# A change to a kernel

A Trainium2 kernel in Tile for eight cores. Each change is traced through the code before it is run; then its result is given, and at the end why.

## The inputs

The reference program's inputs, by name, type and shape, before any split over the cores:

~~~text
x: bfloat16 [2, 2048, 512]
ctx_1024: bfloat16 [2, 77, 512]
cond_1024: bfloat16 [2, 512]
L0_xcond_Wq: bfloat16 [512, 512]
L0_xcond_bq: bfloat16 [512]
L0_xcond_Wkv: bfloat16 [512, 1024]
L0_xcond_bkv: bfloat16 [1024]
L0_xcond_Wp: bfloat16 [512, 512]
L0_xcond_bp: bfloat16 [512]
L0_xcond_Wss_q: bfloat16 [512, 1024]
L0_xcond_bss_q: bfloat16 [1024]
L0_xcond_Wss_kv: bfloat16 [512, 1024]
L0_xcond_bss_kv: bfloat16 [1024]
L1_xcond_ada_w: bfloat16 [512, 3072]
L1_xcond_ada_b: bfloat16 [3072]
L1_xcond_qkv_w: bfloat16 [512, 1536]
L1_xcond_qkv_b: bfloat16 [1536]
L1_xcond_self_o_w: bfloat16 [512, 512]
L1_xcond_self_o_b: bfloat16 [512]
L1_xcond_norm2_g: bfloat16 [512]
L1_xcond_norm2_b: bfloat16 [512]
L1_xcond_q_w: bfloat16 [512, 512]
L1_xcond_q_b: bfloat16 [512]
L1_xcond_kv_w: bfloat16 [512, 1024]
L1_xcond_kv_b: bfloat16 [1024]
L1_xcond_cross_o_w: bfloat16 [512, 512]
L1_xcond_cross_o_b: bfloat16 [512]
L1_xcond_mlp_w1: bfloat16 [512, 2048]
L1_xcond_mlp_b1: bfloat16 [2048]
L1_xcond_mlp_w2: bfloat16 [2048, 512]
L1_xcond_mlp_b2: bfloat16 [512]
~~~

## The kernel

This version passes the check below. Parts that the changes do not touch are left out, as marked.

~~~python
from contextlib import ExitStack
import concourse.bass as bass
import concourse.tile as tile
from concourse import mybir
from concourse.masks import make_identity
BF = mybir.dt.bfloat16
F32 = mybir.dt.float32
AF = mybir.ActivationFunctionType
ALU = mybir.AluOpType
AX = mybir.AxisListType
GROUPS = [list(range(8))]
INV = 32 ** -0.5
ALL = ("core_a", "core_b", "hbm")
VEC_ROWS = [
    ("L0_xcond_bss_q", 8),
    ("L0_xcond_bss_kv", 8),
    ("L1_xcond_ada_b", 24),
    ("L0_xcond_bq", 4),
    ("L0_xcond_bkv", 8),
    ("L1_xcond_qkv_b", 12),
    ("L1_xcond_norm2_g", 4),
    ("L1_xcond_norm2_b", 4),
# ... lines 23 to 26 left out
def input_shard_spec():
    return {
        "x": (None, ALL, None),
        "L0_xcond_Wss_q": (None, ALL),
        "L0_xcond_Wss_kv": (None, ALL),
        "L1_xcond_ada_w": (None, ALL),
    }
def kernel(tc, ins, outs):
    with ExitStack() as ctx:
        build(tc, ins, outs, ctx)
def build(tc, ins, outs, ctx):
    nc = tc.nc
    out = outs[0]
    I = {k.replace("L0_xcond_", "a_").replace("L1_xcond_", "b_"): v for k, v in ins.items()}
    def pool(name, bufs=1, **kw):
        return ctx.enter_context(tc.tile_pool(name=name, bufs=bufs, **kw))
    const = pool("const")
    small = pool("small", bufs=8)
    work = pool("work", bufs=2)
    ppool = pool("ppool", bufs=4)
    opool = pool("opool", bufs=2)
    arena = pool("arena")
    KB = 1024
    SPLIT = 35 * KB
    lo, hi = [0], [SPLIT]
    def at(cursor, shape, dtype, name, bufs=1):
        n = 1
        for d in shape[1:]:
            n *= d
        n *= 2 if dtype == BF else 4
        n = (n + 31) // 32 * 32
        off = cursor[0]
        cursor[0] += n * bufs
        assert cursor is not lo or cursor[0] <= SPLIT, (name, cursor[0])
        def make():
            return arena.tile(shape, dtype, offset=off, tag=name, name=name, bufs=bufs)
        return make
    def order(later, first, sync=False):
        cls = mybir.DependencyClass.Sync if sync else mybir.DependencyClass.NoSync
        tc.add_manual_dep(
            getattr(later, "ins", later),
            getattr(first, "ins", first).name,
            mybir.DependencyInfo(cls, mybir.DependencyReason.DATA),
            reason="issue order",
        )
        return later
    pre0 = const.tile([128, 1], F32, name="pre0")
    first = nc.vector.memset(pre0[:], 0.0)
    ident = const.tile([128, 128], BF, name="ident")
    make_identity(nc, ident[:])
    kb_t, v33_t = {}, {}
    for name in "ab":
# ... lines 79 to 82 left out
        else:
            kb_t[name] = const.tile([128, 4, 2, 308], BF, name="Kblk_b")
            v33_t[name] = const.tile([128, 2, 16, 33], BF, name="v33_b")
            order(nc.vector.memset(kb_t[name][:], 0.0), first)
        order(nc.vector.memset(v33_t[name][:, :, :, 32:33], 1.0), first)
    headmask = const.tile([128, 4], F32, name="headmask")
    nc.vector.memset(headmask[:], 0.0)
    for hh in range(4):
        nc.vector.memset(headmask[32 * hh : 32 * hh + 32, hh : hh + 1], 1.0)
    def load_w(name, cursor=None, after=None):
        w = I[name]
        shape = [128, w.shape[0] // 128, w.shape[1]]
        t = at(cursor, shape, BF, f"w_{name}")() if cursor else const.tile(shape, BF, name=f"w_{name}")
        ld = nc.sync.dma_start(out=t[:], in_=w[:, :].rearrange("(k p) n -> p k n", p=128))
        if after is not None:
            order(ld, after, sync=True)
        return t
    ones_mat = const.tile([128, 128], BF, name="ones_mat")
    nc.vector.memset(ones_mat[:], 1.0)
    vb = at(lo, [128, 3, 512], BF, "vb")()
    vb_self = const.tile([128, 512], BF, name="vb_self")
    nc.vector.memset(vb_self[:], 0.0)
    nc.vector.memset(vb[:], 0.0)
    vb_row = {"a": 0, "b": 1, "proj": 2}
    cst = const.tile([8, 128], BF, name="cst")
    nc.scalar.dma_start(out=cst[:], in_=ins["cond_1024"][:, :].rearrange("b (k p) -> (b k) p", p=128))
    nc.scalar.activation(pre0[:], pre0[:], AF.Tanh)
    x_sb = at(lo, [128, 4, 512], BF, "x_sb")()
    ctx_sb = const.tile([128, 2, 512], BF, name="ctx_sb")
    wss_q = load_w("a_Wss_q", lo)
    wss_kv = load_w("a_Wss_kv", lo)
    adaw = load_w("b_ada_w", lo)
    x_load = []
    for b in range(2):
        x_load.append(
            lambda b=b: nc.sync.dma_start(
                out=x_sb[:, 2 * b : 2 * b + 2, :], in_=ins["x"][b].rearrange("(w t) c -> t w c", t=128)
            )
        )
        if b == 0:
            x_load[0]()
            nc.sync.dma_start(out=ctx_sb[:77, :, :], in_=ins["ctx_1024"][:, :, :].rearrange("b t c -> t b c"))
    nrows = sum(n for _, n in VEC_ROWS)
    st = at(lo, [128, 128], BF, "st")()
    offs = {}
    o = 0
    for i, (name, n) in enumerate(VEC_ROWS):
        eng = nc.scalar if i < 4 else nc.gpsimd
        eng.dma_start(out=st[o : o + n, :], in_=ins[name][:].rearrange("(n p) -> n p", p=128))
        offs[name.replace("L0_xcond_", "a_").replace("L1_xcond_", "b_")] = o
        o += n
    neghalf = const.tile([128, 4], F32, name="neghalf")
    nc.gpsimd.memset(neghalf[:], -0.5)
    psum_a = tc.tile_pool(name="psA", bufs=8, space=bass.MemoryType.PSUM)
    psA = psum_a.__enter__()
    pe_us = [0.0]
    def mm(o_, lhsT, rhs, **kw):
        n = 1
        for d in rhs.shape[1:]:
            n *= d
        pe_us[0] += max(n, 52) / 1950
        return nc.tensor.matmul(o_, lhsT=lhsT, rhs=rhs, **kw)
    def transpose(o_, i_):
        n = i_.shape[0]
        pe_us[0] += 128 / 1950
        nc.tensor.transpose(o_, i_, ident[:n, :n])
    pe_order = tc.manual_schedule(engines={mybir.EngineType.PE})
    pe_order.__enter__()
    def keep_warm(pp, n, tag="g"):
        ps = pp.tile([128, 512], F32, tag=tag, name="warm")
        for _ in range(n):
            mm(
                ps[:], lhsT=ident[:], rhs=kb_t["b"][:].rearrange("p c b t -> p (c b t)")[:, 0:512], start=True, stop=True
            )
    cps = psA.tile([128, 8], BF, tag="g", name="cps0")
    transpose(cps[:], cst[:, :])
    th = const.tile([128, 8], F32, name="th")
    sT = const.tile([128, 2, 4], BF, name="sT")
    nc.scalar.activation(th[:], cps[:], AF.Tanh, scale=0.5)
    silu2 = nc.vector.scalar_tensor_tensor(
        out=sT[:].rearrange("p b k -> p (b k)"), in0=th[:], scalar=1.0, in1=cps[:], op0=ALU.add, op1=ALU.mult
    )
    mps = psA.tile([128, 5, 2], F32, tag="g", name="mps")
    for j in range(5):
        w, c0 = ((wss_q, 0), (wss_kv, 0), (adaw, 0), (adaw, 1), (adaw, 2))[j]
        for k in range(4):
            mm(
                mps[:, j, :], lhsT=w[:, k, 128 * c0 : 128 * c0 + 128], rhs=sT[:, :, k], start=k == 0, stop=k == 3
            )
    mymod = const.tile([128, 10], F32, name="mymod")
    nc.scalar.activation(mymod[:], mps[:].rearrange("p j b -> p (j b)"), AF.Copy, scale=0.5)
    evmod = const.tile([128, 8, 10], F32, name="evmod")
# ... lines 175 to 178 left out
        cc.wait_inc(recv, inc, acquire=[evmod[:]])
    for i, (name, c0) in enumerate((("a_bkv", 512), ("b_kv_b", 512), ("b_qkv_b", 1024), ("a_bp", 0))):
        ld = nc.sync.dma_start(out=vb_self[0:1, :] if i == 2 else vb[0:1, i - (i > 2), :], in_=I[name][c0 : c0 + 512].rearrange("(o n) -> o n", o=1))
        order(ld, sent, sync=True)
    wq = load_w("a_Wq", hi, after=sent)
    wkv = at(lo, [128, 4, 1024], BF, "w_a_Wkv")()
    for h in range(2):
# ... lines 186 to 188 left out
        )
        order(ld, sent, sync=True)
    wp = load_w("a_Wp", hi, after=sent)
    def bcast(name, cursor=None):
        t = at(cursor, [128, 512], BF, f"bc_{name}")() if cursor else const.tile([128, 512], BF, name=f"bc_{name}")
        order(nc.sync.dma_start(out=t[:], in_=I[name][:].partition_broadcast(128)), sent, sync=True)
        return t
    bp_bc = bcast("a_bp", lo)
    order(x_load[1](), sent, sync=True)
    every_q = [const.tile([128, 8, 256], BF, name=f"every_q{b}") for b in range(2)]
    every_k = [const.tile([128, 2, 8, 256], BF, name=f"every_k{b}") for b in range(2)]
# ... lines 200 to 202 left out
    qkvw_in = I["b_qkv_w"][:, :].rearrange("(k p) n -> p k n", p=128)
    order(nc.sync.dma_start(out=wqk_in, in_=qkvw_in[:, :, 0:1024]), sent, sync=True)
    order(nc.sync.dma_start(out=wv[:], in_=qkvw_in[:, :, 1024:1536]), sent, sync=True)
    ow = load_w("b_self_o_w", after=sent)
    kvw = load_w("b_kv_w", after=sent)
# ... lines 208 to 212 left out
    keep_warm(psA, 5)
    vps = psA.tile([128, 128], BF, tag="g", name="vps")
    transpose(vps[:, :nrows], st[:nrows, :])
    vecs = const.tile([128, nrows], F32, name="vecs")
    nc.vector.tensor_copy(vecs[:], vps[:, :nrows])
    def col(name, i=0, n=1):
        return vecs[:, offs[name] + i : offs[name] + i + n]
    qkb = const.tile([128, 8], F32, name="qkb")
    for qk in range(2):
        for s2 in range(2):
            i0 = offs["b_qkv_b"] + 4 * qk
            nc.gpsimd.tensor_copy(
                qkb[64 * qk : 64 * qk + 64, :].rearrange("p (c s) -> p s c", s=2)[:, s2, :],
                vecs[64 * s2 : 64 * s2 + 64, i0 : i0 + 4],
            )
    mb = const.tile([128, 8, 5], F32, name="mb")
    ob = offs["a_bss_q"]
    nc.vector.tensor_copy(mb[:, :, 0:2], vecs[:, ob : ob + 16].rearrange("p (j r) -> p r j", j=2))
    nc.vector.tensor_copy(mb[:, :, 2:5], vecs[:, ob + 16 : ob + 40].rearrange("p (r j) -> p r j", j=3))
    nc.vector.tensor_scalar_add(mb[:, 0:4, 0:2], mb[:, 0:4, 0:2], 1.0)
    ada_scale = mb[:].rearrange("p (h x) j -> p h (x j)", h=2)[:, :, 8:16].rearrange("p h (y z) -> p h y z", z=4)
    mb_done = nc.vector.tensor_scalar_add(ada_scale[:, :, :, 0:2], ada_scale[:, :, :, 0:2], 1.0)
    M = const.tile([128, 8, 5, 2], F32, name="M")
    nc.vector.tensor_tensor(
        M[:],
        evmod[:].rearrange("p r (j b) -> p r j b", b=2),
        mb[:].unsqueeze(3).to_broadcast([128, 8, 5, 2]),
        ALU.add,
    )
    Mb = const.tile([128, 8, 5, 2], BF, name="Mb")
    nc.vector.tensor_copy(Mb[:], M[:])
    mod_q = lambda c, b: M[:, c, 0, b : b + 1]
    mod_kv = lambda c, b: M[:, c, 1, b : b + 1]
    ada = lambda c, b: M[:, c // 3, 2 + c % 3, b : b + 1]
    stats_after = [silu2]
    last_rs, last_ve, sent_o = [None], [None], []
    def stats(xin, mv, n):
        s6 = small.tile([128, 6], F32, tag="s6", name="s6")
        order(nc.vector.bn_stats(s6[:n, :], xin), stats_after[0])
        nc.vector.bn_aggr(mv, s6[:n, :])
    def rstd(mv, n, m, eps):
        ve = small.tile([128, 4], F32, tag="ve", name="ve")
        last_ve[0] = nc.vector.tensor_scalar_add(ve[:n, :m], mv[:n, :m, 1], eps)
        rs = small.tile([128, 4], F32, tag="rs", name="rs")
        last_rs[0] = nc.gpsimd.tensor_tensor(rs[:n, :m], ve[:n, :m], neghalf[:n, :m], ALU.pow)
        if sent_o:
            order(last_rs[0], sent_o[-1])
        return rs
    def layernorm(xin, n, eps, tag):
        mv = small.tile([128, 4, 2], F32, tag="mv", name="mv")
        stats(xin, mv[:n, 0, :], n)
        rs = rstd(mv, n, 1, eps)
        xn = work.tile([128, 512], BF, tag="xn_" + tag, name="xn", bufs=1)
        scaled = nc.vector.tensor_scalar(
            out=xn[:n, :], in0=xin, scalar1=mv[:n, 0, 0:1], scalar2=rs[:n, 0:1], op0=ALU.subtract, op1=ALU.mult
        )
        if n < 128:
            order(scaled, mb_done)
        return xn
    xn_mk = at(hi, [128, 512], BF, "xn", bufs=4)
    def ln_pair(xs, eps, act):
        mv = small.tile([128, 4, 2], F32, tag="mv4", name="mv4")
        for w in range(2):
            stats(xs(w), mv[:, w, :], 128)
        rs = rstd(mv, 128, 2, eps)
        nm = small.tile([128, 4], F32, tag="nm", name="nm")
        nc.vector.scalar_tensor_tensor(
            out=nm[:, 0:2], in0=mv[:, 0:2, 0], scalar=-1.0, in1=rs[:, 0:2], op0=ALU.mult, op1=ALU.mult
        )
        res = []
        for w in range(2):
            xn = xn_mk()
            if w and act:
                nc.scalar.activation(xn[:], xs(w), AF.Identity, bias=nm[:, w : w + 1], scale=rs[:, w : w + 1])
            else:
                nc.vector.tensor_scalar(
                    out=xn[:], in0=xs(w), scalar1=rs[:, w : w + 1], scalar2=nm[:, w : w + 1], op0=ALU.mult, op1=ALU.add
                )
            res.append(xn)
        return res
    def pair_T(xn, pp, act, between=None):
        if act:
            pss = [pp.tile([128, 2, 2, 128], BF, tag="g", name="pairT") for _ in range(2)]
        else:
            whole = pp.tile([128, 4, 2, 128], BF, tag="g", name="pairT")
            pss = [whole[:, 0:2, :, :], whole[:, 2:4, :, :]]
        for w in range(2):
            for c in range(4):
                transpose(pss[c // 2][:, c % 2, w, :], xn[w][:, c * 128 : (c + 1) * 128])
            if w == 0 and between:
                between()
        return pss
    def pair_modulate(dst, pss, scale, shift, act):
        for c in range(4):
            src = pss[c // 2][:, c % 2, :, :].rearrange("p w t -> p (w t)")
            if c >= 2 and act:
                nc.scalar.activation(dst(c), src, AF.Identity, bias=shift(c), scale=scale(c))
            else:
                nc.vector.tensor_scalar(
                    out=dst(c), in0=src, scalar1=scale(c), scalar2=shift(c), op0=ALU.mult, op1=ALU.add
                )
    def to_channels(xn, ps_pool, act=False, scale=None, shift=None, tag="", dst=None):
        hT = dst or work.tile([128, 4, 128], BF, tag="hT" + tag, name="hT", bufs=1)
        n = 2 if act else 4
        for c0 in range(0, 4, n):
            ps = ps_pool.tile([128, n, 128], BF, tag="g", name="tps")
            for c in range(n):
                transpose(ps[:, c, :], xn[:, (c0 + c) * 128 : (c0 + c + 1) * 128])
            if scale is None:
                (nc.scalar.copy if c0 and act != "v" else nc.vector.tensor_copy)(hT[:, c0 : c0 + n, :], ps[:])
                continue
            for c in range(n):
                k = c0 + c
                if c0:
                    nc.scalar.activation(hT[:, k, :], ps[:, c, :], AF.Identity, bias=shift(k), scale=scale(k))
                else:
                    nc.vector.tensor_scalar(
                        out=hT[:, k, :], in0=ps[:, c, :], scalar1=scale(k), scalar2=shift(k), op0=ALU.mult, op1=ALU.add
                    )
        return hT
    def ctx_T(src_tok, cT, pp, mod=None, cp=None):
        for b in range(2):
            ps = pp.tile([128, 4, 128], BF, tag="g", name="cps")
            for c in range(4):
                transpose(ps[:, c, :77], src_tok[b][:77, c * 128 : (c + 1) * 128])
            if mod is None:
                (cp or nc.vector.tensor_copy)(cT[:, :, b, :], ps[:, :, :77])
            else:
                for c in range(4):
# ... lines 342 to 345 left out
                    else:
                        nc.vector.tensor_scalar(
# ... lines 348 to 351 left out
                            op0=ALU.mult,
                            op1=ALU.add,
                        )
        return cT
    def ctx_k(cT, w, kbias, name, pp):
        kb = kb_t[name]
        def fill(c, b, ps):
            nc.vector.scalar_tensor_tensor(
                out=kb[:, c, b, :].rearrange("p (h t) -> p h t", h=4),
                in0=ps[:, b, :].unsqueeze(1).to_broadcast([128, 4, 77]),
                scalar=vecs[:, offs[kbias] + c : offs[kbias] + c + 1],
                in1=headmask[:].unsqueeze(2).to_broadcast([128, 4, 77]),
                op0=ALU.add,
                op1=ALU.mult,
            )
        for c in range(4):
            ps = pp.tile([128, 2, 77], F32, tag="g", name="kps")
# ... lines 369 to 375 left out
    def ctx_kT(cT, w, pp):
        for c in range(4):
            ps = pp.tile([128, 2, 77], F32, tag="g", name="kps")
# ... lines 379 to 382 left out
            nc.vector.scalar_tensor_tensor(
# ... lines 384 to 386 left out
                in1=headmask[:].unsqueeze(2).to_broadcast([128, 4, 77]),
                op0=ALU.add,
                op1=ALU.mult,
            )
            nc.scalar.activation(kT_a1[:, c, :], ps[:, 1, :], AF.Identity, bias=col("a_bkv", c))
    def value_bias(ps, name, n=128, **kw):
        mm(ps, lhsT=ones_mat[:, :n], rhs=vb_self[:] if name == 'self' else vb[:, vb_row[name], :], **kw)
    def ctx_v(cT, w, name, pp, act, batches=(0, 1)):
        v33 = v33_t[name]
        for b in batches:
            ps = pp.tile([128, 512], F32, tag="g", name="vps2")
            value_bias(ps[:77, :], name, 77, start=True, stop=False)
            for k in range(4):
                mm(
                    ps[:77, :], lhsT=cT[:, k, b, :], rhs=w[:, k, 512:1024], start=False, stop=k == 3
                )
            cp = nc.scalar.copy if act else nc.vector.tensor_copy
            cp(v33[:77, b, :, 0:32], ps[:77, :].rearrange("p (h d) -> p h d", d=32))
            yield
    def softmax(qT, kb, b, pp, act=False):
        ss = work.tile([128, 16, 77], BF, tag="ss", name="ss")
        P = work.tile([128, 16, 77], BF, tag="P", name="P")
        for c in range(4):
            sp = pp.tile([128, 4, 77], F32, tag="g", name="sps")
# ... lines 411 to 413 left out
            mx = small.tile([128, 4], F32, tag="mx", name="mx")
            nc.vector.tensor_reduce(mx[:], sp[:], AX.X, ALU.max)
            if act and c % 2:
                nmx = small.tile([128, 4], F32, tag="nmx", name="nmx")
# ... lines 418 to 420 left out
                        P[:, 4 * c + h, :], sp[:, h, :], AF.Exp, scale=INV, bias=nmx[:, h : h + 1]
                    )
            else:
                nc.vector.tensor_tensor(
                    ss[:, 4 * c : 4 * c + 4, :], sp[:], mx[:].unsqueeze(2).to_broadcast([128, 4, 77]), ALU.subtract
                )
                if act:
                    nc.scalar.activation(P[:, 4 * c : 4 * c + 4, :], ss[:, 4 * c : 4 * c + 4, :], AF.Exp, scale=INV)
                elif c % 2:
                    nc.scalar.activation(
                        P[:, 4 * c - 4 : 4 * c + 4, :], ss[:, 4 * c - 4 : 4 * c + 4, :], AF.Exp, scale=INV
                    )
            if c % 2:
                yield 2
        return P
    def softmax_T(qT, kb, b, pp, wide=False):
        PT = work.tile([128, 16, 128], BF, tag="PT", name="PT")
        n = 2 if wide else 1
        for c0 in range(0, 4, n):
            sps = pp.tile([128, n, 4, 128], F32, tag="g", name="sps")
            for c in range(c0, c0 + n):
                sp = sps[:, c - c0, :, :]
                for h in range(4):
                    mm(sp[:77, h, :], lhsT=kb[:, c, b, 77 * h : 77 * h + 77], rhs=qT(c), start=True, stop=True)
            for c in range(c0, c0 + n):
                nc.scalar.activation(PT[:77, 4 * c : 4 * c + 4, :], sps[:77, c - c0, :, :], AF.Exp, scale=INV)
            yield 1, 0.65 if c0 == 2 else 0.0
        return PT
    def p_transposed(P, pp, act):
        PT = work.tile([128, 16, 128], BF, tag="PT", name="PT")
        yield
        for half in range(2):
            tp = pp.tile([128, 8, 128], BF, tag="g", name="ptps")
            for h in range(8):
                transpose(tp[:77, h, :], P[:, 8 * half + h, :])
            cp = nc.scalar.copy if act is True or (act == "half" and half) else nc.vector.tensor_copy
            cp(PT[:77, 8 * half : 8 * half + 8, :], tp[:77, :, :])
            yield
        return PT
    def apply_v(PT, v33, b, pp, keep=None):
        O = work.tile([128, 16, 32], BF, tag="O", name="O")
        for half in range(2):
            op = pp.tile([128, 8, 33], F32, tag="g", name="ops")
            for h in range(8):
                mm(
                    op[:, h, :],
                    lhsT=PT[:77, 8 * half + h, :],
                    rhs=v33[:77, b, 8 * half + h, :],
                    start=True,
                    stop=True,
                )
            rl = small.tile([128, 8], F32, tag="rl", name="rl")[:] if keep is None else keep(half)
            nc.vector.reciprocal(rl, op[:, :, 32])
            nc.vector.tensor_tensor(
                O[:, 8 * half : 8 * half + 8, :], op[:, :, 0:32], rl.unsqueeze(2).to_broadcast([128, 8, 32]), ALU.mult
            )
            if half == 0:
                yield 1, 0.8
        return O
    def proj(lT, w, pp, ps=None):
        fresh = ps is None
        ps = pp.tile([128, 512], F32, tag="g", name="pps") if fresh else ps
        for k in range(4):
            mm(ps[:], lhsT=lT(k), rhs=w[:, k, :], start=fresh and k == 0, stop=k == 3)
            if k == 1:
                yield 0, 0.0
        return ps
    def run(gen):
        while True:
            try:
                next(gen)
            except StopIteration as e:
                return e.value
    x1 = const.tile([128, 4, 512], F32, name="x1")
    every_v = const.tile([128, 2, 8, 132], BF, name="every_v")
    hTb_mk = [at(c, [128, 4, 256], BF, f"hTb{i}") for i, c in ((0, lo), (1, hi))]
    qTb_mk = [at(c, [128, 4, 256], BF, f"qTb{i}") for i, c in ((0, lo), (1, hi))]
    mine_qk_mk = [at(c, [128, 8, 256], BF, f"mine_qk{i}") for i, c in ((0, lo), (1, hi))]
    mine_v_mk = [at(c, [128, 8, 2, 2, 33], BF, f"mine_v{i}") for i, c in ((0, lo), (1, hi))]
    hTall_mk = [at(c, [128, 4, 256], BF, f"hTall{i}") for i, c in ((0, lo), (1, hi))]
    cT0_mk = at(lo, [128, 4, 2, 77], BF, "cT_a")
    keep_warm(psA, 5)
    xns = [ln_pair(lambda w: x_sb[:, w, :], 1e-5, True)]
    stats_after[0] = last_ve[0]
    cn = [layernorm(ctx_sb[:77, b, :], 77, 1e-5, f"_{b}") for b in range(2)]
    hTb, qTb, mine_v = {}, {}, {}
    def modulate0(b, pp, act):
        hTb[b] = hTb_mk[b]()
        pair_modulate(
            lambda c: hTb[b][:, c, :], pair_T(xns[b], pp, act), lambda c: mod_q(c, b), lambda c: mod_q(4 + c, b), act
        )
    def qproj0(b, pp, act):
        qT = qTb[b] = qTb_mk[b]()
        for cp in range(2):
            ps = pp.tile([128, 2, 256], F32, tag="g", name="qps")
# ... lines 516 to 527 left out
            else:
                nc.vector.tensor_tensor(
                    qT[:, c : c + 2, :], ps[:], col("a_bq", c, 2).unsqueeze(2).to_broadcast([128, 2, 256]), ALU.add
                )
            yield
    def alltoall(whole, *pairs):
        with tc.collective(replica_groups=GROUPS, shared_outs=whole, sems=1) as cc:
            (recv,) = cc.sems
            inc = 0
            for dst, src in pairs:
                inc += cc.remote_dma_broadcast_einops(dst, src, remote_sem=recv, rearrange="R p S c -> S p R c")
            cc.wait_inc(recv, inc, acquire=whole)
            return cc.last_trigger
    xn1, sent_v = [], {}
    def ln_tile(xin, eps, act):
        mv = small.tile([128, 4, 2], F32, tag="mv", name="mv")
        stats(xin, mv[:, 0, :], 128)
        rs = rstd(mv, 128, 1, eps)
        xn = xn_mk()
        if act:
            nm = small.tile([128, 4], F32, tag="nm", name="nm")
            nc.vector.scalar_tensor_tensor(
                out=nm[:, 0:1], in0=mv[:, 0, 0:1], scalar=-1.0, in1=rs[:, 0:1], op0=ALU.mult, op1=ALU.mult
            )
            ln_last.append(nc.scalar.activation(xn[:], xin, AF.Identity, bias=nm[:, 0:1], scale=rs[:, 0:1]))
            order(ln_last[0], last_ve[0])
        else:
            ln_last.append(
                nc.vector.tensor_scalar(
                    out=xn[:], in0=xin, scalar1=mv[:, 0, 0:1], scalar2=rs[:, 0:1], op0=ALU.subtract, op1=ALU.mult
                )
            )
        return xn
    ln_last = []
    cT1 = const.tile([128, 4, 2, 77], BF, name="cT_b")
    cross = []
    def take_cross():
        while cross:
            yield
        cross.append(True)
    def block0(b, pp, act):
# ... lines 569 to 578 left out
        if act:
            for w in range(2):
                ps = pp.tile([128, 512], F32, tag="g", name="x1ps")
# ... lines 582 to 584 left out
            for c in range(4):
                nc.gpsimd.tensor_tensor(
                    kb_t["a"][:, c, 1, :].rearrange("p (h t) -> p h t", h=4),
                    kT_a1[:, c, :].unsqueeze(1).to_broadcast([128, 4, 77]),
# ... lines 589 to 591 left out
            for t in (2, 3):
                nc.gpsimd.tensor_tensor(x1[:, t, :], x_sb[:, t, :], bp_bc[:], ALU.add)
            nc.gpsimd.memset(every_k[1][:], 0.0)
        for w in range(2):
            PTs.append((yield from p_transposed(Ps[w], pp, "half" if act else False)))
# ... lines 597 to 604 left out
        OT = arena_OT[b]()
# ... lines 606 to 613 left out
        for w in range(2):
            t = 2 * b + w
            ps = yield from proj(
                lambda k: OT[:, k, 128 * w : 128 * w + 128], wp, pp, x1ps[w] if act else None
            )
            if act:
                xn1.append(ln_tile(ps[:], 1e-6, w))
            else:
                nc.vector.tensor_tensor(x1[:, t, :], ps[:], x1[:, t, :], ALU.add)
            yield
        xn = xn1 if act else ln_pair(lambda w: x1[:, 2 * b + w, :], 1e-6, act)
# ... lines 625 to 631 left out
        for w in range(len(x1ps)):
            order(nc.scalar.copy(x1[:, w, :], x1ps[w][:]), ln_last[1])
        yield
        yield
# ... lines 636 to 638 left out
        for rp in range(4):
            ps = pp.tile([128, 2, 256], F32, tag="g", name="qkps")
# ... lines 641 to 655 left out
            else:
                stats_after[0] = nc.vector.tensor_tensor(
                    mine[:, r : r + 2, :], ps[:], qkb[:, r : r + 2].unsqueeze(2).to_broadcast([128, 2, 256]), ALU.add
                )
            yield
# ... lines 661 to 666 left out
        for w in range(2):
            ps = pp.tile([128, 512], F32, tag="g", name="vps3")
# ... lines 669 to 677 left out
    nc.vector.memset(every_q[0][64:128, :, :], 0.0)
    order(nc.gpsimd.memset(every_k[0][:], 0.0), last_rs[0])
    for b in range(2):
        mine_v[b] = mine_v_mk[b]()
        order(nc.gpsimd.memset(mine_v[b][:, :, :, :, 32:33], 1.0), last_rs[0])
    order(nc.gpsimd.memset(every_q[1][64:128, :, :], 0.0), last_rs[0])
    for k in range(4):
        nc.gpsimd.tensor_copy(
            wqk[:, k, :].rearrange("p (r q c) -> p q r c", q=2, c=64),
            wqk_in[:, k, :].rearrange("p (q r c) -> p q r c", q=2, c=64),
# ... lines 688 to 691 left out
    run(block0(0, psA, True))
    pe_order.__exit__(None, None, None)
    psum_a.__exit__(None, None, None)
    def psum(name, bufs):
        return ctx.enter_context(
            tc.tile_pool(name=name, bufs=bufs, space=bass.MemoryType.PSUM, reuse_waits="tile")
        )
# ... lines 699 to 705 left out
    PW = {}
# ... lines 707 to 720 left out
    W = {}
    def load_mlp():
        W[1] = w1_mk()
        for k in range(4):
            ld = nc.sync.dma_start(out=W[1][:, k, :], in_=I["b_mlp_w1"][128 * k : 128 * k + 128, :])
            order(ld, sent_v[0], sync=True)
            yield 2
        while not b1_done:
            yield
        w2 = w2_mk()
        for k in range(4):
# ... lines 732 to 734 left out
            )
            order(ld, sent_v[1], sync=True)
            yield 3
        yield 4
        W[2] = w2
    ows, g_half, gb2 = [], [], []
    def gate_rows(ps, c0, b):
        for c in range(4):
            mm(
                ps[:, 128 * c : 128 * c + 128],
                lhsT=Mb[:, (c0 + c) // 3, 2 + (c0 + c) % 3, b : b + 1].to_broadcast([128, 128]),
                rhs=ident[:],
                start=True,
                stop=True,
            )
    def prep():
        for b in range(2):
            ps = ps_g.tile([128, 512], F32, tag="g", name="gps")
            gate_rows(ps, 8, b)
            g = const.tile([128, 512], BF, name=f"gmsa{b}")
            nc.vector.tensor_copy(g[:], ps[:])
            dst = ow if b else const.tile([128, 4, 512], BF, name="ow0")
            nc.gpsimd.tensor_tensor(dst[:], ow[:], g[:].unsqueeze(1).to_broadcast([128, 4, 512]), ALU.mult)
            ows.append(dst)
            gr = const.tile([128, 512], BF, name=f"gr{b}")
# ... lines 760 to 766 left out
        for b in range(2):
            ps = ps_g.tile([128, 512], F32, tag="g", name="gps")
            gate_rows(ps, 20, b)
            g = const.tile([128, 512], BF, name=f"ghalf{b}")
            nc.vector.tensor_scalar_mul(g[:], ps[:], 0.5)
            g_half.append(g)
            t2 = const.tile([128, 512], F32, name=f"gb2{b}")
# ... lines 774 to 779 left out
    def block0_b1():
        yield
        xns.append(ln_pair(lambda w: x_sb[:, 2 + w, :], 1e-5, False))
        modulate0(1, ps_g, False)
        yield
        yield from block0(1, ps_g, False)
        b1_done.append(True)
    def gelu_tanh(gT, ps, mg):
        h = PW["gh"]()
        nc.vector.tensor_tensor(
            h[:], ps[:], col("b_mlp_b1", 4 * mg, 4).unsqueeze(2).to_broadcast([128, 4, 128]), ALU.add
        )
        z = PW["gs"]()
        nc.vector.tensor_mul(z[:], h[:], h[:])
        nc.vector.scalar_tensor_tensor(
            out=z[:], in0=z[:], scalar=1.0 / 0.044715, in1=h[:], op0=ALU.add, op1=ALU.mult
        )
        return [
            lambda: order(
                nc.scalar.activation(z[:], z[:], AF.Tanh, scale=0.7978845608028654 * 0.044715), last_exp[0]
            ),
            lambda: nc.vector.scalar_tensor_tensor(
                out=gT[:, 4 * mg : 4 * mg + 4, :], in0=z[:], scalar=1.0, in1=h[:], op0=ALU.add, op1=ALU.mult
            ),
        ]
# ... lines 805 to 820 left out
    def wait(units, us):
        yield units, us
    def post(t, orecv, tail, safe=False):
        b = t // 2
        pp = ps_sc if tail else ps_g
        tag = f"_{t % 2}"
        yield from wait(5, 2.4)
        while not prep_done:
            yield
        OT = to_channels(orecv[:].rearrange("p r c -> p (r c)"), pp, "v" if last_post else False, tag=tag)
        yield from wait(2, 0.55)
        ps = yield from proj(lambda k: OT[:, k, :], ows[b], pp)
        x2 = PW["x2"]()
        nc.vector.tensor_tensor(x2[:], ps[:], x1[:, t, :], ALU.add)
        xn = layernorm(x2[:], 128, 1e-6, tag)
        xp2 = PW["xb"]()
        order(nc.gpsimd.tensor_tensor(xp2[:], x2[:], co_bc[:], ALU.add), last_rs[0])
        yield from wait(4, 3.3)
        hT = to_channels(
# ... lines 840 to 842 left out
        qT = work.tile([128, 4, 128], BF, tag="qT" + tag, name="qT", bufs=1)
        n = 2 if last_post else 4
        for c0 in range(0, 4, n):
            ps = pp.tile([128, n, 128], F32, tag="g", name="qps")
            for c in range(n):
                for k in range(4):
                    mm(
                        ps[:, c, :],
                        lhsT=q2w[:, k, (c0 + c) * 128 : (c0 + c + 1) * 128],
                        rhs=hT[:, k, :],
                        start=k == 0,
                        stop=k == 3,
                    )
                if c == 1 and not last_post:
                    yield 0, 0.0
            if c0:
                for c in range(n):
                    nc.scalar.activation(qT[:, c0 + c, :], ps[:, c, :], AF.Identity, bias=col("b_q_b", c0 + c))
            else:
                nc.vector.tensor_tensor(
                    qT[:, 0:n, :], ps[:], col("b_q_b", 0, n).unsqueeze(2).to_broadcast([128, n, 128]), ALU.add
                )
        yield from wait(1, 0.2)
        yield from take_cross()
        while tail and gelu_early and len(tasks) > 1:
            yield
        if safe:
            P = yield from softmax(lambda c: qT[:, c, :], kb_t["b"], b, pp, True)
            PT = yield from p_transposed(P, pp, False)
            O = yield from apply_v(PT, v33_t["b"], b, pp)
        else:
            PT = yield from softmax_T(lambda c: qT[:, c, :], kb_t["b"], b, pp, tail)
            if tail:
                pre = small.tile([128, 1], F32, tag="ve", name="pre")
                nc.scalar.activation(pre[:77, :], PT[:77, 15, 127:128], AF.Gelu_apprx_tanh)
                gelu_on.append(True)
            O = yield from apply_v(
                PT, v33_t["b"], b, pp, lambda half: recips[:, 64 + 16 * t + 8 * half : 72 + 16 * t + 8 * half]
            )
        yield from wait(1, 0.85)
        OT = to_channels(O[:].rearrange("p h d -> p (h d)"), pp, bool(last_post), tag=tag)
        cross.clear()
        if tail and not safe:
            f = send_flags()
            add_task(f, "flags")
            advance(f)
        yield from wait(2, 0.55)
        ps = yield from proj(lambda k: OT[:, k, :], cow, pp)
        x3 = PW["x3"]()
        nc.vector.tensor_tensor(x3[:], ps[:], xp2[:], ALU.add)
        xn = layernorm(x3[:], 128, 1e-6, tag)
        xp3 = PW["xb"]()
        order(nc.gpsimd.tensor_tensor(xp3[:], x3[:], gb2[b][:], ALU.add), last_rs[0])
        if tail and not safe:
            all_clear.append(True)
            for f in held2:
                f()
        yield from wait(4, 3.3)
        hT = to_channels(
            xn, pp, bool(last_post), lambda c: ada(16 + c, b), lambda c: ada(12 + c, b), dst=PW["hm"]()
        )
        if t < 3:
            prio[t] = 2
        yield from wait(2, 0.9)
        while not b1_done:
            yield
        while t == 2 and last_post and cross and not gelu_on:
            yield
        early = t == 2 and bool(last_post) and not gelu_on
        gT = PW["gT"]()
        if early:
            gelu_early.append(True)
            pre = small.tile([128, 1], F32, tag="ve", name="pre")
            order(nc.scalar.activation(pre[:], hT[:, 0, 0:1], AF.Gelu_apprx_tanh), last_exp[0])
        native = early or bool(gelu_on)
        steps = []
        def next_steps():
            for left in steps:
                left.pop(0)()
            steps[:] = [left for left in steps if left]
        for mg in range(4):
            ps = (ps_g if mg % 2 else pp).tile([128, 4, 128], F32, tag="g", name="m1ps")
# ... lines 925 to 927 left out
                    mm(
                        ps[:, m, :],
                        lhsT=W[1][:, k, 128 * mm_ : 128 * mm_ + 128],
                        rhs=hT[:, k, :],
                        start=k == 0,
                        stop=k == 3,
                    )
                if m == 1 or last_post and m < 3:
                    yield 0, 0.0
                if m == 2:
                    next_steps()
            if native:
                for m in range(4):
                    nc.scalar.activation(
                        gT[:, 4 * mg + m, :], ps[:, m, :], AF.Gelu_apprx_tanh, bias=col("b_mlp_b1", 4 * mg + m)
                    )
            else:
                steps.append(gelu_tanh(gT, ps, mg))
            yield 0, 0.0
        while steps:
            yield 1, 0.5
            next_steps()
        if early:
            pre = small.tile([128, 1], F32, tag="ve", name="pre")
            nc.scalar.activation(pre[:], gT[:, 15, 0:1], AF.Exp, scale=0.0)
            gelu_early.clear()
        if t == 2 and last_post:
            prio[2] = 3
        while 2 not in W:
            yield
        y = PW["y"]()
        t3 = PW["t1"]()
        for c0 in (0, 256):
            n = 256
            ps = pp.tile([128, n], F32, tag="g", name="m2ps")
            for m in range(16):
                if m % 4 == 3 or last_post and m % 2:
                    yield 0, 0.0
                mm(ps[:], lhsT=gT[:, m, :], rhs=W[2][:, m, c0 : c0 + n], start=m == 0, stop=m == 15)
            nc.vector.scalar_tensor_tensor(
                out=t3[:, c0 : c0 + n],
                in0=ps[:],
                scalar=2.0 if native else 1.0,
                in1=g_half[b][:, c0 : c0 + n],
                op0=ALU.mult,
                op1=ALU.mult,
            )
            nc.vector.tensor_tensor(y[:, c0 : c0 + n], t3[:, c0 : c0 + n], xp3[:, c0 : c0 + n], ALU.add)
            if t == 3:
                gather_out(y, t, c0, n)
        if t < 3:
            if clock[0] > 114 and not last_post:
                held.append(lambda: gather_out(y, t, 0, 512))
            elif t == 2 and last_post and not all_clear:
                held2.append(lambda: gather_out(y, t, 0, 512))
            else:
                gather_out(y, t, 0, 512)
    RATE = 0.375
    tasks, sleep, ready, key, last_post = [], {}, {}, {}, []
    clock, credit, T = [0], [0.0], [0.0]
    held, held2, all_clear = [], [], []
    prio = {"load": 0, "b1": 1, "prep": 1, "flags": 3, 0: 0, 1: 0, 2: 0, 3: -1}
    def add_task(g, name):
        tasks.append(g)
        key[id(g)] = name
        sleep[id(g)] = 0
        ready[id(g)] = 0.0
    add_task(load_mlp(), "load")
    add_task(prep(), "prep")
    add_task(block0_b1(), "b1")
    def by_prio():
        return sorted(tasks, key=lambda g: prio[key[id(g)]])
    def advance(g):
        before = pe_us[0]
        r = next(g, StopIteration)
        if r is StopIteration:
            tasks.remove(g)
            return None
        units, us = (1, 0.25) if r is None else r if isinstance(r, tuple) else (r, 0.25)
        sleep[id(g)] = clock[0] + units
        used = pe_us[0] - before
        ready[id(g)] = T[0] + used + us
        return used
    def step(rate=RATE):
        clock[0] += 1
        credit[0] = min(credit[0] + rate, 3.0)
        left = min(credit[0], 0.6) if clock[0] > 6 else 1.3
        for g in by_prio():
            chain = prio[key[id(g)]] == 0 and credit[0] > -1.0
            if (left > 0 or chain) and g in tasks and sleep[id(g)] <= clock[0]:
                used = advance(g) or 0.0
                credit[0] -= used
                left -= used
    def send_o(t, osbs, safe=False):
        if t == 0 and not safe:
            for b in range(2):
                for w in range(2):
                    nc.gpsimd.tensor_tensor(x1[:, 2 * b + w, :], x1[:, 2 * b + w, :], grs[b][:], ALU.add)
        orecv = opool.tile([128, 8, 64], BF, tag="orecv", name="orecv")
        with tc.collective(replica_groups=GROUPS, shared_outs=[orecv[:]], sems=1) as cc:
# ... lines 1028 to 1043 left out
        if t == 3:
            last_post.append(True)
            prio[2] = 1
            for f in held:
                f()
    recips = const.tile([128, 128], F32, name="recips")
    flags = const.tile([128, 8], F32, name="flags")
    flag_i = const.tile([128, 1], mybir.dt.int32, name="flag_i")
    ones = const.tile([128, 1], F32, name="ones")
    nc.vector.memset(ones[:], 1.0)
    def send_flags():
        bad = const.tile([128, 128], F32, name="bad")
        nc.vector.tensor_scalar(out=bad[:], in0=recips[:], scalar1=1e30, scalar2=None, op0=ALU.is_gt)
        nc.vector.scalar_tensor_tensor(
            out=bad[:], in0=recips[:], scalar=1e-30, in1=bad[:], op0=ALU.is_lt, op1=ALU.add
        )
        mine = small.tile([128, 1], F32, tag="ve", name="mybad")
        nc.vector.tensor_reduce(mine[:], bad[:], AX.X, ALU.add)
        with tc.collective(replica_groups=GROUPS, shared_outs=[flags[:]], sems=1) as cc:
            (recv,) = cc.sems
            inc = cc.remote_dma_broadcast_einops(
                flags[:].rearrange("p (r f) -> p r f", f=1), mine[:], remote_sem=recv, repeat="R p f -> S p R f"
            )
            cc.wait_inc(recv, inc, acquire=[flags[:]])
            sent_o.append(cc.last_trigger)
        yield 14, 6.3
        ps = ps_g.tile([1, 8], F32, tag="g", name="flagps")
        nc.tensor.matmul(ps[:], lhsT=ones[:], rhs=flags[:], start=True, stop=True)
        total = small.tile([1, 1], F32, tag="ve", name="total")
        nc.vector.tensor_reduce(total[:], ps[:], AX.X, ALU.add)
        nc.vector.tensor_scalar_min(total[:], total[:], 1.0)
        nc.vector.tensor_copy(flag_i[0:1, :], total[:])
    def safe_strip(t, s2):
        b = t // 2
        q0 = 128 * (t % 2) + 64 * s2
        osb = opool.tile([128, 4, 2, 32], BF, tag="osb", name="osb")
        acc = ps_acc.tile([128, 4, 2, 33], F32, tag="acc", name="acc")
        for i in range(4):
            qs = work.tile([128, 4, 128], BF, tag="hT_0", name="qs", bufs=1)[:, 0, :]
# ... lines 1083 to 1085 left out
            for hh in range(2):
                halves = []
                mx = small.tile([128, 2], F32, tag="ve", name="smx")
                for h in range(2):
                    sc = ps_sc.tile([128, 2, 512], F32, tag="g", name="sc")
# ... lines 1091 to 1101 left out
                nm = small.tile([128, 1], F32, tag="ve", name="snm")
                nc.vector.tensor_tensor(nm[:], mx[:, 0:1], mx[:, 1:2], ALU.max)
                nc.vector.tensor_scalar_mul(nm[:], nm[:], -INV)
                for h in range(2):
                    p = ppool.tile([128, 2, 512], BF, tag="p", name="p")
                    nc.scalar.activation(p[:], halves[h][:], AF.Exp, scale=INV, bias=nm[:, 0:1])
                    tp = ps_g.tile([128, 8, 128], BF, tag="g", name="tp")
                    for c in range(8):
                        nc.tensor.transpose(tp[:, c, :], p[:, c // 4, 128 * (c % 4) : 128 * (c % 4) + 128], ident[:])
                    pT = work.tile([128, 8, 128], BF, tag="PT", name="pT")
# ... lines 1112 to 1123 left out
        rl = small.tile([128, 4, 2], F32, tag="rls", name="rls")
# ... lines 1125 to 1129 left out
    def strip_units(t):
        b = t // 2
        osbs = []
        for s2 in range(2):
            acc = ps_acc.tile([128, 4, 2, 33], F32, tag="acc", name="acc")
            q0 = 128 * (t % 2) + 64 * s2
            def av(g, p, acc=acc):
                for hh in range(2):
                    for i in range(4):
                        mm(
                            acc[:, i, hh, :],
                            lhsT=p[:, hh, 128 * i : 128 * i + 128],
                            rhs=every_v[:, b, g // 2, 66 * (g % 2) + 33 * hh : 66 * (g % 2) + 33 * hh + 33],
                            start=(g == 0 and hh == 0 and i == 0),
                            stop=(g == 15 and hh == 1 and i == 3),
                            skip_group_check=True,
                        )
            def finish(s2=s2, acc=acc):
                n = 8 * (2 * t + s2)
                rl = recips[:, n : n + 8].rearrange("p (i h) -> p i h", h=2)
                nc.vector.reciprocal(rl, acc[:, :, :, 32])
                osb = opool.tile([128, 4, 2, 32], BF, tag="osb", name="osb")
                nc.vector.tensor_tensor(
                    osb[:], acc[:, :, :, 0:32], rl.unsqueeze(3).to_broadcast([128, 4, 2, 32]), ALU.mult
                )
                osbs.append(osb)
                if s2 == 1:
                    send_o(t, osbs)
            for g in range(16):
                sc = ps_sc.tile([128, 2, 512], F32, tag="g", name="sc")
# ... lines 1160 to 1167 left out
                p = ppool.tile([128, 2, 512], BF, tag="p", name="p")
                last_exp[0] = nc.scalar.activation(p[:], sc[:], AF.Exp, scale=INV)
                queue.append((av, g, p, finish if g == 15 else None))
                yield
    queue, last_exp = [], [None]
    def drain(n):
        while len(queue) > n:
            f, g, p, done = queue.pop(0)
            f(g, p)
            if done:
                done()
    with tc.manual_schedule(engines={mybir.EngineType.PE}):
# ... lines 1180 to 1183 left out
        for t in range(4):
            while t == 2 and not b1_done:
                step(2.0)
            for _ in strip_units(t):
# ... lines 1188 to 1192 left out
        warm = ps_acc.tile([128, 128], F32, tag="acc", name="warm")
        warm_rhs = kb_t["b"][:].rearrange("p c b t -> p (c b t)")[:, 0:128]
        while tasks:
            used = 0.0
            moved = False
            for g in by_prio():
                if not used and g in tasks and ready[id(g)] <= T[0]:
                    used = advance(g) or 0.0
                    moved = True
            T[0] += used
            if not moved:
                mm(warm[:], lhsT=ident[:], rhs=warm_rhs, start=True, stop=True)
                T[0] += 128 / 1950
# ... lines 1206 to 1210 left out
~~~

## The check

Each version is built for the chip and then run in the instruction-level simulator with its race detector on. The run must end, and the outputs must be finite and agree with the reference within bounds. A version can fail by a data race, a semaphore race, a deadlock, NaN or inf, wrong values, a read of memory that it has not written, or a refusal by the build. The simulator fills memory that was never written with NaN and refuses most reads of bytes that still belong to an earlier tile. Tile gives a tile its slot at its first write; tiles of one tag take their slots in the order in which the code first writes them, while other ready work may be reordered; a deadlock over slots is found when the kernel is built.

## Change 1, to the kernel above

~~~diff
--- before.py
+++ after.py
@@ -131,8 +131,6 @@
         eng.dma_start(out=st[o : o + n, :], in_=ins[name][:].rearrange("(n p) -> n p", p=128))
         offs[name.replace("L0_xcond_", "a_").replace("L1_xcond_", "b_")] = o
         o += n
-    neghalf = const.tile([128, 4], F32, name="neghalf")
-    nc.gpsimd.memset(neghalf[:], -0.5)
     psum_a = tc.tile_pool(name="psA", bufs=8, space=bass.MemoryType.PSUM)
     psA = psum_a.__enter__()
     pe_us = [0.0]
@@ -249,12 +247,12 @@
     def stats(xin, mv, n):
         s6 = small.tile([128, 6], F32, tag="s6", name="s6")
         order(nc.vector.bn_stats(s6[:n, :], xin), stats_after[0])
-        nc.vector.bn_aggr(mv, s6[:n, :])
+        last_ve[0] = nc.vector.bn_aggr(mv, s6[:n, :])
     def rstd(mv, n, m, eps):
-        ve = small.tile([128, 4], F32, tag="ve", name="ve")
-        last_ve[0] = nc.vector.tensor_scalar_add(ve[:n, :m], mv[:n, :m, 1], eps)
         rs = small.tile([128, 4], F32, tag="rs", name="rs")
-        last_rs[0] = nc.gpsimd.tensor_tensor(rs[:n, :m], ve[:n, :m], neghalf[:n, :m], ALU.pow)
+        last_rs[0] = nc.gpsimd.tensor_scalar(
+            out=rs[:n, :m], in0=mv[:n, :m, 1], scalar1=eps, scalar2=-0.5, op0=ALU.add, op1=ALU.pow
+        )
         if sent_o:
             order(last_rs[0], sent_o[-1])
         return rs
@@ -457,6 +455,7 @@
             cp(PT[:77, 8 * half : 8 * half + 8, :], tp[:77, :, :])
             yield
         return PT
+    o_last = [None]
     def apply_v(PT, v33, b, pp, keep=None):
         O = work.tile([128, 16, 32], BF, tag="O", name="O")
         for half in range(2):
@@ -471,7 +470,7 @@
                 )
             rl = small.tile([128, 8], F32, tag="rl", name="rl")[:] if keep is None else keep(half)
             nc.vector.reciprocal(rl, op[:, :, 32])
-            nc.vector.tensor_tensor(
+            o_last[0] = nc.vector.tensor_tensor(
                 O[:, 8 * half : 8 * half + 8, :], op[:, :, 0:32], rl.unsqueeze(2).to_broadcast([128, 8, 32]), ALU.mult
             )
             if half == 0:
@@ -882,6 +881,8 @@
         yield from wait(1, 0.85)
         OT = to_channels(O[:].rearrange("p h d -> p (h d)"), pp, bool(last_post), tag=tag)
         cross.clear()
+        if tail and m2_last[0] is not None:
+            order(m2_last[0], o_last[0])
         if tail and not safe:
             f = send_flags()
             add_task(f, "flags")
@@ -964,7 +965,7 @@
                 if m % 4 == 3 or last_post and m % 2:
                     yield 0, 0.0
                 mm(ps[:], lhsT=gT[:, m, :], rhs=W[2][:, m, c0 : c0 + n], start=m == 0, stop=m == 15)
-            nc.vector.scalar_tensor_tensor(
+            m2_last[0] = nc.vector.scalar_tensor_tensor(
                 out=t3[:, c0 : c0 + n],
                 in0=ps[:],
                 scalar=2.0 if native else 1.0,
@@ -985,7 +986,7 @@
     RATE = 0.375
     tasks, sleep, ready, key, last_post = [], {}, {}, {}, []
     clock, credit, T = [0], [0.0], [0.0]
-    held, held2, all_clear = [], [], []
+    held, held2, all_clear, m2_last = [], [], [], [None]
     prio = {"load": 0, "b1": 1, "prep": 1, "flags": 3, 0: 0, 1: 0, 2: 0, 3: -1}
     def add_task(g, name):
         tasks.append(g)
~~~

### Trace

1. Hunks in order.
 - Hunk 1 removes `neghalf` ([128,4] F32, pool `const`) and its GpSimd memset.
 - Hunk 2 sets `last_ve[0]` to the `bn_aggr` in `stats`, drops the `ve` tile and its add in `rstd`, and computes `rs` by one `nc.gpsimd.tensor_scalar` (add eps, then pow -0.5) from `mv[:n, :m, 1]`.
 - Hunks 3 and 4 add `o_last` and record the multiply of `apply_v`.
 - Hunk 5 adds `order(m2_last[0], o_last[0])` in `post` under `if tail and m2_last[0] is not None`.
 - Hunks 6 and 7 record the MLP gate instruction and create `m2_last = [None]`.

2. Removed name. The printed reader of `neghalf` was the pow in `rstd`, and that line is replaced. The memset had no handle and took part in no `order` call, so no wait is orphaned. The left-out lines cannot be searched for the name.

3. The new GpSimd instruction. Output `rs[:n, :m]` and input `mv[:n, :m, 1]` both lie in pool `small`, in SBUF; PSUM, which the Trainium skill's PSUM page closes to GpSimd, is not touched. The input steps 2 floats (8 bytes) along the partition, with m = 1 or 2, and starts at partition 0, on a 4-byte address. Both scalars are immediates. `ALU.pow` already ran on this engine in the old tensor_tensor, and `ALU.add` runs there elsewhere. The result is (var + eps) to the power -0.5, the same formula as before. For m = 2 the columns are mv[:,0,1] and mv[:,1,1], one variance per tile, which matches `rs[:, w:w+1]`.

4. Who writes `mv` before the read? In `ln_pair`, `stats(xs(w), mv[:, w, :], 128)` runs for w = 0 and 1, so both variances are written. In `layernorm`, `mv[:n, 0, :]` is written for n = 77 or 128, and the read uses the same n. In `ln_tile` only column 0 is written and m = 1 reads only that. The VectorE to GpSimd dependency is on a tile and is tracked automatically; it replaces the earlier dependency through `ve`. Nothing unwritten is read.

5. Tag `ve` now serves only `pre`, `mybad`, `total`, `smx` and `snm`. The widest is [128,2] F32, still within 8 slots. Fewer tiles use the ring, so no user waits longer for a slot. Tags `rs`, `mv`, `mv4` and `s6` keep their counts. SBUF use shrinks.

6. Moved meaning of `last_ve`. After the first `ln_pair`, `stats_after[0] = last_ve[0]` is the bn_aggr of w = 1. The context layernorms' bn_stats then follow it on VectorE. That bn_aggr belongs to `xns[0]` and needs only `x_sb` and, by its bn_stats' order edge, the earlier `silu2`, so there is no loop.

7. `order(ln_last[0], last_ve[0])` in `ln_tile`. For w = 0 the VectorE scale goes into `ln_last[0]`. For w = 1 `stats` sets `last_ve` to the second bn_aggr, then the order makes the first scale wait for it. Can the second bn_aggr need the first scale? Its input is `x1ps[1]`, a separate PSUM tile that exists before the projection, and s6 and mv have 8 slots. `xn` has 4 slots. The edge already pointed from an earlier traced instruction to a later one, at the add after this same bn_aggr, so the new target is strictly nearer the input. No cycle forms.

8. The new order edge on the ordinary path. `order(later, first)` makes the latest recorded gate multiply wait behind the latest attention multiply, both on VectorE. Is `o_last[0]` set? `apply_v` ran just above in the same post, so it is. Which `m2_last` is it at that moment? If it were tile 1's, a cycle could follow, so the count matters.

9. Tail schedule. Tile 3 waits while `gelu_early` is set with more than one task. If tile 2 went early, it clears `gelu_early`, takes priority 3 and enters its second MLP matmul, yielding before odd m. One chunk is two matmuls of 256 columns, 512/1950 = 0.26 us. Tile 3 then yields 0.65 us in `softmax_T`, 0.8 in `apply_v` and 0.85 before `to_channels`. These gaps take about 3, 4 and 4 chunks. The first half of tile 2 needs 8 yields, so its gate multiply is traced in the third gap, before the order call. `m2_last` is then tile 2's c0 = 0, or c0 = 256 if other gaps give more chunks.

10. Can `o_last` depend on that multiply? It is traced about when or after `o_last` itself was traced. `o_last` reads PSUM from `ps_sc`, the tail pool; the delayed multiply holds a `ps_g` tile. In the step 9 schedule, PE work traced before the `apply_v` matmuls does not want that slot back. Its other operands, `t3` and `g_half`, are not read by tile 3's attention. Tags `hT_1`, `qT_1` and `xn__1` are separate from tile 2's `_0`. What follows the multiply is `y` and its gather, which `held2` sends only after tile 3's x3. So the edge points backward at most to an instruction that nothing before it needs.

11. Data effect. Delaying a VectorE instruction inside one queue leaves tile dependencies in force. `order` here is NoSync on one engine, and no value or semaphore is altered.

12. The safe path. The guard lacks `not safe`, unlike the block below it. If a safe post ran with `tail` true, `m2_last` could be a finished earlier post's that work ahead of `o_last` needs, a cycle found at build. The call that passes `tail` for safe posts is in the left-out lines of send_o or the ending, so this cannot be settled; the nearby `if tail and not safe` suggests such a call may exist.

13. Definition order. `o_last` is defined before any `apply_v` call; `m2_last` is defined at build level before `add_task(post…)` can run, so the closure finds it.

14. Weighing. The rstd rewrite is equivalent and its operands are legal. The riskiest new access is the order edge in `post`; on the ordinary tail it is closed by `pp = ps_sc if tail else ps_g` together with the chunk count of step 9. The remaining risk is a deadlock through a safe post with tail set, or through an `m2_last` of an older tile. The forecast is a pass, with deadlock as the likely alternative.

Verdict before the run: it passes the check (chance of passing: 60 in 100).

### Result

The version was refused by the build.

~~~text
AssertionError: tensor_scalar on nc.gpsimd: op0=add and op1=pow must each be one of bypass, add, subtract, mult, max, min, is_equal, is_gt, is_ge, is_le, is_lt, the Pool engine's TENSOR_SCALAR op set (neuron-cc: NCC_IXCG966 "Instruction engine check failed (Pool)"; a bit-vector op pair is a Vector-engine-only form there, NCC_IBIR766). not_equal and the bit-vector ops run on nc.vector.tensor_scalar; divide, pow, mod and abs_max on neither engine's tensor_scalar
~~~

## Trying a fix

The message refuses a `tensor_scalar` on `nc.gpsimd` with op0=add and op1=pow. Add is in the Pool set that it lists; pow is not, and it says pow runs on neither engine's tensor_scalar. The change's fused line in `rstd` has exactly this pair; step 3 of the trace inferred its legality from the old pow, which was a `tensor_tensor`, another form. Moving the line to VectorE would not help. A repair that keeps pow must give it a tensor exponent again, so `neghalf` and its memset return. The add of eps can stay on GpSimd as a one-op tensor_scalar, written into `rs`, and the pow then runs in place. `ve` and the VectorE add stay removed. The order behind `sent_o[-1]` belongs on the add, now first of the two. No other printed tensor_scalar uses pow.

~~~diff
--- before.py
+++ after.py
@@ -132,4 +132,6 @@
         offs[name.replace("L0_xcond_", "a_").replace("L1_xcond_", "b_")] = o
         o += n
+    neghalf = const.tile([128, 4], F32, name="neghalf")
+    nc.gpsimd.memset(neghalf[:], -0.5)
     psum_a = tc.tile_pool(name="psA", bufs=8, space=bass.MemoryType.PSUM)
     psA = psum_a.__enter__()
@@ -251,9 +253,8 @@
     def rstd(mv, n, m, eps):
         rs = small.tile([128, 4], F32, tag="rs", name="rs")
-        last_rs[0] = nc.gpsimd.tensor_scalar(
-            out=rs[:n, :m], in0=mv[:n, :m, 1], scalar1=eps, scalar2=-0.5, op0=ALU.add, op1=ALU.pow
-        )
+        shifted = nc.gpsimd.tensor_scalar(out=rs[:n, :m], in0=mv[:n, :m, 1], scalar1=eps, scalar2=None, op0=ALU.add)
+        last_rs[0] = nc.gpsimd.tensor_tensor(rs[:n, :m], rs[:n, :m], neghalf[:n, :m], ALU.pow)
         if sent_o:
-            order(last_rs[0], sent_o[-1])
+            order(shifted, sent_o[-1])
         return rs
     def layernorm(xin, n, eps, tag):
~~~

The add alone is in the allowed set, and the pow returns to the tensor_tensor form of the passing kernel. The in-place pow reads `rs` after the add through a tracked dependency, on the same partitions. `neghalf` costs 16 bytes of data per partition, as before. The open risk is a fault that the refusal hid: `order(m2_last[0], o_last[0])` may close a cycle, above all if a safe post runs with `tail` set. A pass is somewhat more likely. Chance of passing: 64 in 100.

The patched version passed the check.

The run confirms that the one-op add builds on GpSimd and that the in-place pow gives values within bounds; the patched version was not run on a chip. The patch cures the fault for the check. It gives up the single fused instruction and the removal of `neghalf`; the add stays off VectorE. The cycle that the forecast feared at `order(m2_last[0], o_last[0])` did not show. No run tested the moved `order` alone.

## Why change 1 failed

The deciding rule comes from the build's message: which ALU ops GpSimd accepts depends on the instruction form, and in a tensor_scalar both ops must belong to that form's own set. Before the change the exponent came from a tensor in `nc.gpsimd.tensor_tensor`, a form that the build accepts with `ALU.pow`. The add of eps ran as `nc.vector.tensor_scalar_add`, but its engine was not what protected the code: the patched version runs that add on GpSimd and builds.

On a chip. The build refuses this version, so no program exists and nothing reaches a chip.

The trace in hindsight. Step 3 went wrong. It closed the new operand with "`ALU.pow` already ran on this engine in the old tensor_tensor, and `ALU.add` runs there elsewhere", which assumes that an op accepted by an engine in one instruction form is accepted in every form. The `ALU.add` calls that the kernel before the change prints on GpSimd are tensor_tensor too, and no printed line of that kernel runs `nc.gpsimd.tensor_scalar` at all. The passing code kept a [128, 4] constant tile, a memset and a separate VectorE add for what one tensor_scalar with two immediates would express, a sign that the short form might be closed. The exact op set is not printed in the code; the message supplies it.

Step 14 forecast a pass on the same gap: "its operands are legal" holds for memory, stride and alignment, but it does not cover the op pair, which was never tested. The deadlocks weighed in steps 8, 9, 10 and 12 were not reported for the failing version; the patched version keeps that `order(m2_last[0], o_last[0])` edge and passed the check.

To carry over. When a change folds a tensor_tensor into a tensor_scalar on GpSimd, check each ALU op against that instruction form's own set; `pow` accepted in tensor_tensor says nothing about tensor_scalar.
